# A change to a kernel

A Trainium2 kernel in raw Bass. Each change is traced through the code before it is run; then its result is given, and at the end why.

## The inputs

From the reference program:

~~~python
kernel_name = 'mk_gps_d2_gnn_r8_e9a270'
~~~

The reference program's inputs, by name, type and shape:

~~~text
x: float32 [1250, 512]
src: int32 [21250]
dst: int32 [21250]
L0_gnn_Wl1: float32 [512, 512]
L0_gnn_bl1: float32 [512]
L0_gnn_Wr1: float32 [512, 512]
L0_gnn_Wl2: float32 [512, 512]
L0_gnn_bl2: float32 [512]
L0_gnn_Wr2: float32 [512, 512]
L0_mix_Wq: float32 [512, 512]
L0_mix_Wk: float32 [512, 512]
L0_mix_Wv: float32 [512, 512]
L0_mix_W1: float32 [512, 512]
L0_mix_W2: float32 [512, 512]
L0_ffn_Wg: float32 [512, 8]
L0_ffn_bg: float32 [8]
L0_ffn_W1: float32 [8, 512, 256]
L0_ffn_b1: float32 [8, 256]
L0_ffn_W2: float32 [8, 256, 512]
L0_ffn_b2: float32 [8, 512]
L1_gnn_W1: float32 [512, 1024]
L1_gnn_b1: float32 [1024]
L1_gnn_W2: float32 [1024, 512]
L1_gnn_b2: float32 [512]
L1_mix_W_qk: float32 [1024, 512]
L1_ffn_ln_g: float32 [512]
L1_ffn_ln_b: float32 [512]
L1_ffn_Wq: float32 [512, 512]
L1_ffn_Wk: float32 [512, 512]
L1_ffn_Wv: float32 [512, 512]
L1_ffn_Wo: float32 [512, 512]
L1_ffn_qn_g: float32 [64]
L1_ffn_kn_g: float32 [64]
L1_ffn_gate_W: float32 [512, 8]
L1_ffn_gate_b: float32 [8]
L1_ffn_W1: float32 [8, 512, 256]
L1_ffn_b1: float32 [8, 256]
L1_ffn_W2: float32 [8, 256, 512]
L1_ffn_b2: float32 [8, 512]
~~~

## The kernel

This version passes the check below. Parts that the changes do not touch are left out, as marked.

~~~python
from contextlib import ExitStack
import concourse.bass as bass
from concourse import mybir
F32 = mybir.dt.float32
F32R = mybir.dt.float32r
BF16 = mybir.dt.bfloat16
F16 = mybir.dt.float16
I32 = mybir.dt.int32
ALU = mybir.AluOpType
ACT = mybir.ActivationFunctionType
AX_X = mybir.AxisListType.X
N = 1250
D = 512
TILE = 125
NT = N // TILE
FB = D // 128
CH = [(0, 500), (500, 500), (1000, 250)]
E = 8
HID = 256
HEADS, DH = 8, 64
# ... lines 21 to 24 left out
LASTWIN = N - WIN
# ... lines 26 to 29 left out
def build(nc, x, src, dst, L0_gnn_Wl1, L0_gnn_bl1, L0_gnn_Wr1, L0_gnn_Wl2, L0_gnn_bl2, L0_gnn_Wr2,
# ... lines 31 to 37 left out
    with ctx:
        def at(name, shape, dt, offset):
            return nc.alloc_sbuf_tensor_at(name, shape, dt, offset=offset)
# ... lines 41 to 59 left out
        SLOT = 20480
        S = [A0 + 50016 + SLOT * k for k in range(6)]
        WA0 = S[5] + SLOT
        WB0 = WA0 + 16384
        M0 = WB0 + 16384
        CNTB = at("CNTB", [128, N], F32, M0)
        ident = at("ident", [128, 128], F32, M0 + 5024)
        identb = at("identb", [128, 128], BF16, M0 + 5536)
        causal = at("causal", [125, 125], BF16, M0 + 5792)
        m = M0 + 6048
        LNS = [at(f"LNS{r}", [125, 16], F32, m + 64 * r) for r in range(2)]
# ... lines 71 to 79 left out
        xnT = Pair("xnT", [128, FB, N], S[2], SLOT)
# ... lines 81 to 93 left out
        WA = Pair("WA", [128, FB, D], WA0)
        WB = Pair("WB", [128, FB, D], WB0)
        ctxp = Pair("ctx", [128, FB, D], A0)
        kT = [at(f"kT{r}", [128, N], F32, A0 + 16384 + 5024 * r) for r in range(2)]
# ... lines 98 to 103 left out
        AT = at("AT", [125, NT, N], F32R, A0)
        AT32 = at("AT32", [125, NT, N], F32, A0)
# ... lines 106 to 108 left out
        grpI = at("grpI", [GROUPS, N], I32, e0 + 2048)
        srcR = at("srcR", [85, 2, 125], F32, e0 + 7072)
        dstR = at("dstR", [85, 2, 125], F32, e0 + 8096)
        grpR = at("grpR", [GROUPS, N], F32, e0 + 9120)
# ... lines 113 to 120 left out
        iota = at("iota", [125, N], F16, e1)
        iotaw = at("iotaw", [125, WIN], F16, e1 + 2528)
        onesR = at("onesR", [125, 128], F32R, e0 + 2048)
        ohs = [at(f"ohs{r}", [125, N], BF16, e1 + 7808 + 2528 * r) for r in range(NOH)]
# ... lines 125 to 131 left out
        hT = Pair("hT", [128, FB, N], S[4], SLOT)
        inv0 = at("inv0", [128, N], F32, S[4])
        INVB = at("INVB", [128, N], F32, WB0)
        sc = [at(f"sc{r}", [128, 500], F32, WB0 + 5024 + 2016 * r) for r in range(2)]
        xw = [at(f"xw{r}", [125, D], F32, WA0 + 2048 * r) for r in range(WIDE)]
        xnw = [at(f"xnw{r}", [125, D], F32, WA0 + 8192 + 2048 * r) for r in range(2)]
        BIAS = 32
        acc = at("acc", [125, NT, D], F32, S[0])
        hE = [Pair(f"hE{r}", [128, 2, N], S[4 + r], 10016) for r in range(2)]
        W1P = [Pair(f"mW1{r}", [128, FB, HID], (WA0, WB0)[r]) for r in range(2)]
        W2P = [Pair(f"mW2{r}", [128, 2, D], (WA0, WB0)[r] + 8192) for r in range(2)]
# ... lines 143 to 153 left out
        gT = [Pair(f"gT{s}", [E, N], (S[5], A0)[s], 5024) for s in range(2)]
# ... lines 155 to 160 left out
        kv = Pair("kv", [128, FB, D], S[5])
        xq = [at(f"xq{r}", [125, D], F32, S[5] + 16384 + 2048 * r) for r in range(2)]
        q2 = [Pair(f"q2_{r}", [128, FB, QC], S[1] + 8064 * r, 4032) for r in range(2)]
        zT = Pair("zT", [128, FB, N], S[2], SLOT)
        h1T = Pair("h1T", [128, FB, N], S[1], lo_at=S[5])
        y3 = Pair("y3", [125, NT, D], S[4], lo_at=S[0])
        xg = [at(f"xg{r}", [125, D], F32, (S[1], S[1] + 2048, S[1] + 16384, S[1] + 18432)[r]) for r in range(WIDE)]
        xnA = [at(f"xnA{r}", [125, D], F32, S[1] + 4096 + 2048 * r) for r in range(2)]
        xnB = [at(f"xnB{r}", [125, D], F32, S[1] + 8192 + 2048 * r) for r in range(2)]
        b2B = at("b2B", [125, D], F32, S[1] + 12288)
        gt_ = at("gt", [125, D], F32, S[1] + 14336)
        hxT = Pair("hxT", [128, FB, N], S[2], SLOT)
        QA = at("QA", [128, HEADS, N], F32R, A0)
        QA32 = AsF32(QA)
        KA = at("KA", [128, HEADS, N], F32R, S[0])
        KA32 = AsF32(KA)
        KLO = at("KLO", [128, FB, N], F32R, S[4])
        V32 = at("V32", [125, NT, D], F32, S[5])
        V = Pair("V", [125, NT, D], S[2], SLOT)
# ... lines 180 to 190 stand in the diff
        negm = at("negm", [125, NT, 2], F32, XA + 9344)
        ones64 = at("ones64", [125, DH], F32, XA + 9440)
        maskall = at("maskall", [125, 125], BF16, XA + 9696)
        OT32 = at("OT32", [128, FB, N], F32, S[5])
        OT = at("OT", [128, FB, 2, N], F32R, A0)
        yT = Pair("yT", [128, FB, N], S[2], SLOT)
        def dram(name, shape):
            return nc.dram_tensor(name, shape, F32, kind="Internal").ap()
        torch_w = {"Wl1": L0_gnn_Wl1, "Wr1": L0_gnn_Wr1, "Wl2": L0_gnn_Wl2, "Wr2": L0_gnn_Wr2,
                   "Wqk0": L1_mix_W_qk[0:D, :], "Wqk1": L1_mix_W_qk[D:2 * D, :]}
        WT = {k: dram("WT_" + k, (D, D)) for k in torch_w}
        xa = dram("x_mixed", (N, D))
        xb = dram("x_r2", (N, D))
        xc = dram("x_one", (N, D))
        xd = dram("x_two", (N, D))
        xe = dram("x_mix1", (N, D))
        xf = dram("x_three", (N, D))
        def sem(name):
            return ctx.enter_context(nc.semaphore(name))
        filled = [sem(f"filled{b}") for b in range(BANKS)]
        drained = [sem(f"drained{b}") for b in range(BANKS)]
        hi_done = sem("hi_done")
# ... lines 213 to 239 left out
        iota_ready = sem("iota_ready")
        wg_hi, wg_ready = sem("wg_hi"), sem("wg_ready")
        lg_less, lg_exp, gate_ready = sem("lg_less"), sem("lg_exp"), sem("gate_ready")
        hid_done, hid_hi, hid_ready = sem("hid_done"), sem("hid_hi"), sem("hid_ready")
        w_in = [[sem(f"w{m + 1}_in{r}") for m in range(2)] for r in range(2)]
        w_hi = [sem(f"w{m + 1}_hi") for m in range(2)]
        w_ready = [sem(f"w{m + 1}_ready") for m in range(2)]
        bias_placed = sem("bias_placed")
        x2_sum, xn2_lo = sem("x2_sum"), sem("xn2_lo")
        k_min, k_exped, k_hi, k_ready, k_used = (sem(n) for n in ("k_min", "k_exped", "k_hi", "k_ready", "k_used"))
        q_min, q_exped, q_hi, q_ready = (sem(n) for n in ("q_min", "q_exped", "q_hi", "q_ready"))
        kacc_done, self_loops = sem("kacc_done"), sem("self_loops")
        xs_whole, xs_scaled, xs_hi, xs_ready = (sem(n) for n in ("xs_whole", "xs_scaled", "xs_hi", "xs_ready"))
        z_hi, z_ready = sem("z_hi"), sem("z_ready")
        h1_hi, h1_ready = sem("h1_hi"), sem("h1_ready")
        y3_hi, y3_ready = sem("y3_hi"), sem("y3_ready")
        b2_in, x3_sum = sem("b2_in"), sem("x3_sum")
        hx_hi, hx_ready = sem("hx_hi"), sem("hx_ready")
        v_hi, v_ready = sem("v_hi"), sem("v_ready")
# ... lines 259 to 264 stand in the diff
        place, uses = {}, [0] * BANKS
        def plan(key, bank_):
            uses[bank_] += 1
            assert key not in place
            place[key] = (bank_, uses[bank_])
        ring_at = [0]
        def plan_ring(keys, ring=tuple(range(BANKS))):
            for key in keys:
                plan(key, ring[ring_at[0] % len(ring)])
                ring_at[0] += 1
        WORK = [("wt", w, ib) for w in ("k", "2") for ib in range(FB)] + [("vec",)]
        WORK += [("mi", b) for b in range(FB)] + [("g", b) for b in range(FB)]
        WORK += [("wt", "q", ib) for ib in range(FB)]
        def work_after(i):
            return WORK[2 * i:2 * i + 2] if i < NT - 1 else WORK[2 * i:]
        for i in range(NT):
            plan_ring([("xt", 0, i)] + work_after(i))
        for b in range(FB + 1):
            if b == 0:
# ... lines 284 to 355 left out
        NQ = N // QC
# ... lines 357 to 370 left out
            if i >= 3:
                plan_ring([("pv", i - 3)])
        HX = [(f, c) for f in range(FB) for c in range(3)]
        PIECES = [(a, i, q) for i in range(NT) for a in range(2) for q in range(i // 4 + 1)]
        def piece_width(i, q):
            return min(4, i + 1 - 4 * q) * TILE
        def pieces_of(i):
            return [("mx", 0, *p) for p in PIECES if p[1] == i]
        def max_work(b):
            return [("mx", b, *p) for p in PIECES] + [("mt", b, c) for c in range(3)]
        for w in ("q", "k"):
            for i in range(NT + 1):
                if i < NT:
                    plan_ring([("p" + w, i)])
                if i >= 1:
                    plan_ring([("t" + w, i - 1)])
                if w == "k" and i >= 3:
                    plan_ring(pieces_of(i - 3))
        plan_ring(pieces_of(NT - 2) + pieces_of(NT - 1) + [("mt", 0, c) for c in range(3)])
# ... lines 390 to 395 stand in the diff
        def valid(c, j):
            o, w = CH[c]
            return (2 * TILE if TILE * j - o >= 2 * TILE else 0), w
        def chunk_after(g):
            if g >= LAG:
                b, c, a, j = STEPS[g - LAG]
                if a == 1 and j == last_key(c):
                    return (b, c)
            return None
        ring_at[0] = 0
        ov_no = [0]
        between = []
        for g in range(len(STEPS) + LAG):
            if g < len(STEPS):
                plan(("sT", g), g % 3)
                if g % PER_PAIR == 0 and STEPS[g][0] + 1 < FB:
                    between = max_work(STEPS[g][0] + 1)
            if g >= LAG:
                b, c, a, j = STEPS[g - LAG]
# ... lines 415 to 425 left out
        def bank(key):
            return PS[:, place[key][0], :]
        def completed(eng, key, later=0):
            b, n = place[key]
            eng.wait_ge(filled[b], later + n)
        def carried(eng, key, later=0):
            b, n = place[key]
            eng.wait_ge(drained[b], later + n)
        def drain(ins, key):
            ins.then_inc(drained[place[key][0]], 1)
        def natural(w):
            return w.rearrange("(b p) n -> p b n", p=128)
        def row(v, parts=TILE):
            return v.rearrange("(a n) -> a n", a=1).broadcast_to((parts, v.shape[0]))
# ... lines 440 to 464 left out
        act_his, dve_los = [], []
        block = ctx.enter_context(nc.Block())
        @block.sync
        def _(sp):
# ... lines 469 to 474 left out
            def load_vectors():
# ... lines 476 to 481 left out
                for name, v in (("qn_g", L1_ffn_qn_g), ("kn_g", L1_ffn_kn_g)):
                    for h in range(2):
                        sp.dma_start(vecs[COL[name]:COL[name] + 1, h * DH:(h + 1) * DH],
# ... lines 485 to 513 left out
            for i in range(NT + 1):
# ... lines 515 to 523 left out
                if i >= 1:
                    carried(sp, ("mo", i - 1))
                    sp.dma_start(xav[i - 1], xt_[(i - 1) % 2][:]).then_inc(x_out[(i - 1) % 2], 16)
                    for _, name, ib in torch_after(i - 1):
                        if ib == FB - 1:
                            store_transpose(names.index(name))
# ... lines 530 to 541 left out
            def load_transposed(name):
                n = names.index(name)
# ... lines 544 to 631 left out
            completed(sp, ("sT", 2 * PER_PAIR - 1))
# ... lines 633 to 646 left out
        def _(pool):
            steps = [0]
            def link(ins):
                steps[0] += 1
                ins.then_inc(pool_step, 1)
                pool.wait_ge(pool_step, steps[0])
            link(pool.memset(ident[:], 0.0))
            pool.affine_select(out=ident[:], in_=ident[:], compare_op=ALU.not_equal, fill=1.0, base=0,
# ... lines 655 to 661 left out
            link(pool.tensor_copy(identb[:], ident[:]))
            def rounded(pair):
                was = pair.lo32[:]
                none = zero[0:was.shape[0], 0:1].broadcast_to((was.shape[0], was.shape[1] * was.shape[2]))\
# ... lines 666 to 677 left out
            link(pool.iota(iota[:], pattern=[[1, N]], base=0, channel_multiplier=0,
# ... lines 679 to 693 left out
            def split_gate_weights(s):
                pool.wait_ge(moe_in[s], 48)
                for n, pair in enumerate((WgP[s], b2P[s])):
# ... lines 697 to 727 left out
                    x_plus_acc(0, i + 2)
                pool.wait_ge(ln_hi, NT + i + 1)
                pool.tensor_tensor(xn2.lo[:, i, :], xnm[i % 2][:], xn2.hi32[:, i, :], ALU.subtract)\
                    .then_inc(xn2_lo, 1)
            split("Wqk1")
            pool.wait_ge(xn2_lo, NT)
            completed(pool, ("xt", 2, NT - 1))
            for i in range(NT - WIDE, NT):
                x_stored(pool, ("xm0", i))
            pool.memset(kacc[:], 0.0).then_inc(kacc_done, 1)
            for i in range(NT):
                if i == 1:
                    split("Wqk0")
                carried(pool, ("k2", i))
                pool.wait_ge(kacc_done, i + 1)
                pool.tensor_tensor(kacc[:], kacc[:], kx[i % 3][:], ALU.add).then_inc(kacc_done, 1)
            completed(pool, ("kv", FB - 1))
            for i in range(NT):
                pool.tensor_tensor(xn2.lo32[:, i, :], xn2.hi32[:, i, :], xn2.lo[:, i, :].bitcast(F32), ALU.add)\
                    .then_inc(xs_whole, 1)
# ... lines 748 to 753 stand in the diff
                pool.wait_ge(v_hi, i + 1)
                pool.tensor_tensor(V.lo[:, i, :], V32[:, i, :], V.hi32[:, i, :], ALU.subtract).then_inc(v_ready, 1)
            wo_work = [(part, kb) for kb in range(FB) for part in ("hi", "lo")]
            def split_wo(n):
                part, kb = wo_work[n]
                if part == "hi":
                    pool.wait_ge(wo_in, 16)
                    pool.tensor_tensor(Wo.hi[:, kb, :], Wo.lo32[:, kb, :], zero[:, 0:1].broadcast_to((128, D)),
                                       ALU.add).then_inc(wo_hi, 1)
                else:
                    pool.wait_ge(wo_hi, kb + 1)
                    pool.tensor_tensor(Wo.lo[:, kb, :], Wo.lo32[:, kb, :], Wo.hi32[:, kb, :], ALU.subtract)\
                        .then_inc(wo_ready, 1)
            for g, (b, c, a, j) in enumerate(STEPS):
                carried(pool, ("sT", g))
                off, w = valid(c, j)
                if j == 0:
                    if (b, c) != (0, 0):
                        completed(pool, ("ss", *((b, c - 1) if c else (b - 1, 2))))
                    pool.tensor_tensor(sacc[a][:, 0:w], P[g % NP][:, 0:w], zero[0:TILE, 0:1].broadcast_to((TILE, w)),
                                       ALU.add).then_inc(p_added, 1)
                else:
                    pool.wait_ge(p_added, g)
                    pool.tensor_tensor(sacc[a][:, off:w], sacc[a][:, off:w], P[g % NP][:, off:w], ALU.add)\
# ... lines 778 to 785 left out
        def _(act):
            def hi(key, dst_, src_):
                completed(act, key)
                act_his.append(key)
                act.activation(dst_, src_, ACT.Copy).then_inc(hi_done, 1)
            def ln_sqrt(s, i):
                n = lnno[(s, i)]
                st = LNS[n % 2]
                act.wait_ge(ln_var, n + 1)
                act.activation(st[:, 9:10], st[:, 8:9], ACT.Sqrt).then_inc(ln_std, 1)
# ... lines 796 to 799 left out
            def work_hi(key):
# ... lines 801 to 803 left out
                elif key[0] == "mi":
                    b = key[1]
                    act.wait_ge(mi_sum, b + 1)
                    act.activation(MI.hi[:, b, :], MI.lo32[:, b, :], ACT.Copy).then_inc(mi_hi, 1)
# ... lines 808 to 810 left out
            for i in range(NT + 1):
                if i + 1 < NT:
                    ln_sqrt(0, i + 1)
                if i < NT:
                    act.wait_ge(ln_xnf, i + 1)
                    act.activation(xn.hi[:, i, :], xnf[i % 2][:], ACT.Copy).then_inc(ln_hi, 1)
# ... lines 817 to 820 left out
            def k_exp(b):
# ... lines 822 to 825 left out
                for c, (o, w) in enumerate(CH):
# ... lines 827 to 830 left out
            for b in range(FB + 1):
                if b + 1 < FB:
                    k_exp(b + 1)
                if b < FB:
# ... lines 835 to 842 left out
                    drain(act.activation(c1f[:], bank(("c1", b)), ACT.Copy), ("c1", b))
                    hi(("c1t", b), c1[b % 2].hi[:], bank(("c1t", b)).rearrange("p (c d) -> p c d", c=FB))
                if b > 0:
                    carried(act, ("cx", b - 1))
                    act.activation(ctxp.hi[:, b - 1, :], cxt[:], ACT.Copy).then_inc(cx_hi, 1)
# ... lines 848 to 855 left out
            for i in range(NT):
                if i + 1 < NT:
                    q_exp(i + 1)
                for key in torch_after(i):
                    _, name, ib = key
                    n = names.index(name)
# ... lines 862 to 864 left out
                    drain(act.activation(wout[n % 2][:, ib, :], bank(key), ACT.Copy), key)
# ... lines 866 to 904 left out
            for f in range(FB):
                for c, (o, w) in enumerate(CH):
# ... lines 907 to 911 left out
            for f in range(FB):
                for c, (o, w) in enumerate(CH):
# ... lines 914 to 926 left out
            def acc_starts(s):
                for c, (o, w) in enumerate(CH):
                    hi(("gt", s, c), gT[s].hi[:, o:o + w], bank(("gt", s, c))[0:E, 0:w])
                for i in range(NT):
                    key = ("ac", s, i)
                    completed(act, key)
                    drain(act.activation(acc[:, i, :], bank(key)[0:TILE, :], ACT.Copy), key)
            def hidden(s, e, e_, later, func):
                act.wait_ge(bias_placed, e_ + (E * s + 1))
                for f in range(2):
                    if f == 1 and e == 0:
                        gate_exp(s)
                    for c, (o, w) in enumerate(CH):
# ... lines 940 to 953 left out
            for i in range(NT + 1):
                if i + 1 < NT:
                    ln_sqrt(2, i + 1)
                if i < NT:
                    act.wait_ge(ln_xnf, lnno[(2, i)] + 1)
                    act.activation(xn2.hi[:, i, :], xnm[i % 2][:], ACT.Copy).then_inc(ln_hi, 1)
                if i >= 1:
                    ln_T_hi(2, i - 1, xnT)
            for i in range(NT):
# ... lines 963 to 967 left out
                act.activation(kp[i % 2].hi[:], kx[i % 3][:], ACT.Copy).then_inc(k_hi, 1)
# ... lines 969 to 975 left out
            def q_his(g, f):
                carried(act, ("q2", g, f))
                act.activation(q2[g % 2].hi[:, f, :], q2[g % 2].lo32[:, f, :], ACT.Copy).then_inc(q_hi, 1)
            for g in range(NQ):
# ... lines 980 to 984 left out
                for i in (2 * g, 2 * g + 1):
                    act.wait_ge(xs_scaled, i + 1)
                    act.activation(xn2.hi[:, i, :], xn2.lo32[:, i, :], ACT.Copy).then_inc(xs_hi, 1)
            for n, (f, c) in enumerate(HX):
                o, w = CH[c]
                carried(act, ("z", f, c))
                act.activation(zT.hi[:, f, o:o + w], zT.lo32[:, f, o:o + w], ACT.Copy).then_inc(z_hi, 1)
            x_stored(act, ("xq", NT - 2))
            x_stored(act, ("xq", NT - 1))
            for hf in range(2):
                for f, c in HX:
                    o, w = CH[c]
# ... lines 997 to 1002 left out
                    act.activation(h1T.hi[:, f, o:o + w], h1T.lo32[:, f, o:o + w], ACT.Copy).then_inc(h1_hi, 1)
                for i in range(NT):
                    key = ("yy", hf, i)
                    if hf == 0:
                        completed(act, key)
                        drain(act.activation(y3.lo32[:, i, :], bank(key)[0:TILE, :], ACT.Copy,
                                             scale=dinc[:, i:i + 1]), key)
                    else:
                        carried(act, key)
                        act.activation(y3.hi[:, i, :], y3.lo32[:, i, :], ACT.Copy).then_inc(y3_hi, 1)
            def gained(i):
                key = ("xt", 4, i)
                completed(act, key)
                sl = slice(i * TILE, (i + 1) * TILE)
# ... lines 1017 to 1022 left out
                act.activation(hxT.hi[:, :, sl], hxT.lo32[:, :, sl], ACT.Copy).then_inc(hx_hi, 1)
            def v_out(i):
                completed(act, ("pv", i))
                drain(act.activation(V32[:, i, :], bank(("pv", i))[0:TILE, :], ACT.Copy), ("pv", i))
# ... lines 1027 to 1047 left out
            even, odd = slice(0, HEADS, 2), slice(1, HEADS, 2)
            up, down = slice(0, DH), slice(DH, 2 * DH)
            def transposed(w, i):
                return bank(("t" + w, i))[:, 0:FB * TILE].rearrange("p (b n) -> p b n", b=FB)
            for s, (w, dst_, gain) in enumerate((("q", QA, "qn_g"), ("k", KA, "kn_g"))):
                g_ = ccol[:, COL[gain]:COL[gain] + 1]
                squares(s, w, 0)
                roots(s, 0)
                for i in range(NT):
                    if i + 1 < NT:
                        squares(s, w, i + 1)
                        roots(s, i + 1)
                    key = ("t" + w, i)
                    sl = slice(i * TILE, (i + 1) * TILE)
                    completed(act, key)
                    t_ = transposed(w, i)
                    act.activation(dst_[up, even, sl], t_[up], ACT.Copy, scale=g_[up])
                    act_his.append(key)
                    act.activation(dst_[down, odd, sl], t_[down], ACT.Copy, scale=g_[down]).then_inc(hi_done, 1)
                    if w == "k":
                        act.wait_ge(hi_done, len(act_his))
                        act.activation(KA[down, even, sl], KA32[up, even, sl], ACT.Copy)
                        act.activation(KA[up, odd, sl], KA32[down, odd, sl], ACT.Copy).then_inc(k_twice, 1)
            def used_by_v(eng, g):
                b, c, a, j = STEPS[g]
                if j == last_key(c):
# ... lines 1074 to 1089 stand in the diff
                drain(act.activation(P[g % NP][:, off:w], bank(key)[0:TILE, off:w], ACT.Exp), key)
                carried(act, key)
                if g >= NPT:
                    used_by_v(act, g - NPT)
                act.activation(PT[g % NPT].hi[:, off:w], P[g % NP][:, off:w], ACT.Copy).then_inc(p_hi, 1)
                if (b, c) != (0, 0) and (a, j) == (1, 1):
                    out_hi(3 * b + c - 1)
            out_hi(len(CHUNKS) - 1)
            for f, c in WO:
                o, w = CH[c]
                hi(("wo", f, c), yT.hi[:, f, o:o + w], bank(("wo", f, c))[:, 0:w])
            hiddens(1, ACT.Gelu_apprx_tanh)
        @block.vector
        def _(dve):
            steps = [0]
            def link(ins):
                steps[0] += 1
                ins.then_inc(dve_step, 1)
                dve.wait_ge(dve_step, steps[0])
            def lo(key, dst_, src_, hi_):
                dve_los.append(key)
                dve.wait_ge(hi_done, len(dve_los))
                drain(dve.tensor_tensor(dst_, src_, hi_, ALU.subtract), key)
            def ln_stats(s, i, x_):
                n = lnno[(s, i)]
                st = LNS[n % 2]
                if n >= 2:
                    dve.wait_ge(ln_xnf, n - 1)
                link(dve.bn_stats(st[:, 0:6], x_))
                link(dve.bn_aggr(st[:, 6:8], st[:, 0:6]))
                dve.tensor_scalar(st[:, 8:9], st[:, 7:8], EPS, None, ALU.add).then_inc(ln_var, 1)
            def ln_norm(s, i, x_, xnf_):
                n = lnno[(s, i)]
                st = LNS[n % 2]
                dve.wait_ge(ln_std, n + 1)
                link(dve.reciprocal(st[:, 10:11], st[:, 9:10]))
                dve.tensor_scalar(xnf_, x_, st[:, 6:7], st[:, 10:11], ALU.subtract, ALU.mult).then_inc(ln_xnf, 1)
            def ln_T_lo(s, i, T):
                key = ("xt", s, i)
                sl = slice(i * TILE, (i + 1) * TILE)
                lo(key, T.lo[:, :, sl], bank(key)[:, 0:FB * TILE].rearrange("p (b n) -> p b n", b=FB), T.hi32[:, :, sl])
            def work_lo(key):
# ... lines 1132 to 1138 left out
                elif key[0] == "mi":
# ... lines 1140 to 1143 left out
                    sl = slice(b * 128, (b + 1) * 128)
                    dve.tensor_tensor(MI.lo32[:, b, sl], MI.lo32[:, b, sl], ident[:], ALU.add).then_inc(mi_sum, 1)
# ... lines 1146 to 1168 left out
            def k_maxs(b):
                o_ = 8 * (b % 2)
                for c, (o, w) in enumerate(CH):
# ... lines 1172 to 1214 left out
            def edge_rows():
# ... lines 1216 to 1221 left out
                for a in range(2):
                    dve.tensor_scalar(gD[:, a * GROUPS:(a + 1) * GROUPS], ident[0:GROUPS, 0:GROUPS], gst[:, a:a + 1],
                                      None, ALU.mult).then_inc(idx_f, 1)
            def edge_windows():
# ... lines 1226 to 1248 left out
                dve.tensor_tensor(rel[:].rearrange("p (g t) -> p g t", g=GROUPS),
                                  wB[:, 0:GROUPS].rearrange("p (g a) -> p g a", a=1).broadcast_to((TILE, GROUPS, GT)),
# ... lines 1251 to 1288 left out
            def add_group(g, half, w):
# ... lines 1290 to 1292 left out
                ps = PS[0:TILE, 3 * half:3 * half + 3, :].rearrange("p b (j w) -> p (b j) w", w=WIN)[:, 0:NT, :]
# ... lines 1294 to 1307 left out
            with dve.Else():
# ... lines 1309 to 1324 left out
                dve.tensor_copy(AT32[:, :, LASTWIN:N],
                                PS[0:TILE, 0:3, :].rearrange("p b (j w) -> p (b j) w", w=WIN)[:, 0:NT, :])\
                    .then_inc(all_taken, 1)
            for c, (o, w) in enumerate(CH):
# ... lines 1329 to 1348 left out
            for f in range(FB):
                for c, (o, w) in enumerate(CH):
# ... lines 1351 to 1385 left out
            def over(a):
                return a.rearrange("p (t a) -> p t a", a=1).broadcast_to((TILE, NT, E))
            def logits_less_max(s):
                bias_to_place(s, 0, 0)
                bias_to_place(s, 1, 1)
                for c, (o, w) in enumerate(CH):
# ... lines 1392 to 1397 left out
                bg_ = bgB[s][:].rearrange("p (a e) -> p a e", a=1).broadcast_to((TILE, NT, E))
# ... lines 1399 to 1407 left out
            def gate_transposed(s):
                for c, (o, w) in enumerate(CH):
# ... lines 1410 to 1415 left out
            def hidden_parts(s, e, e_, later):
                h = hE[e % 2]
                for n, (f, c) in enumerate([(f, c) for f in range(2) for c in range(3)]):
                    o, w = CH[c]
# ... lines 1420 to 1449 left out
            io_ = iota8[:].rearrange("p (a e) -> p a e", a=1).broadcast_to((TILE, NT, E))
# ... lines 1451 to 1477 left out
            with dve.If(fit == 1):
                for j in range(NT):
                    sl = slice(j * TILE, (j + 1) * TILE)
                    ins = dve.tensor_tensor(AT[:, j, sl], AT[:, j, sl].bitcast(F32), ident[0:TILE, 0:TILE], ALU.add)
                ins.then_inc(self_loops, 1)
            with dve.Else():
                for j in range(NT):
                    sl = slice(j * TILE, (j + 1) * TILE)
                    ins = dve.tensor_tensor(AT32[:, j, sl], AT32[:, j, sl], ident[0:TILE, 0:TILE], ALU.add)
# ... lines 1487 to 1552 left out
            for n, (f, c) in enumerate(HX):
                o, w = CH[c]
# ... lines 1555 to 1560 left out
            for hf in range(2):
                for n, (f, c) in enumerate(HX):
                    o, w = CH[c]
# ... lines 1564 to 1577 left out
            def hx_lo(i):
                sl = slice(i * TILE, (i + 1) * TILE)
# ... lines 1580 to 1607 left out
            def unit_sums(s, i):
# ... lines 1609 to 1612 left out
                link(dve.tensor_reduce(cols[0:TILE, c:c + 8], sqr[i % 2][:].rearrange("p (h d) -> p h d", h=HEADS),
                                       AX_X, ALU.add))
                dve.tensor_scalar(cols[0:TILE, c:c + 8], cols[0:TILE, c:c + 8], 1e-12, (1.0, 1.0 / DH)[s], ALU.add,
                                  ALU.mult).then_inc(unit_sum, 1)
            def unit_norm(s, w, i):
# ... lines 1618 to 1625 left out
                drain(dve.tensor_tensor(unit[i % 2][:].rearrange("p (h d) -> p h d", h=HEADS),
                                        bank(("p" + w, i))[0:TILE, :].rearrange("p (h d) -> p h d", h=HEADS),
                                        r.rearrange("p (h a) -> p h a", a=1).broadcast_to((TILE, HEADS, DH)),
                                        ALU.mult), ("p" + w, i))
            def max_part(key):
                b = key[1]
                if key[0] == "mx":
                    _, b, a, i, q = key
                    completed(dve, key)
                    ins = dve.tensor_reduce(chmax[:, a, i, q:q + 1], bank(key)[0:TILE, 0:piece_width(i, q)], AX_X,
                                            ALU.max)
                    drain(ins, key)
                    if key == ("mx", b, *PIECES[-1]):
                        carried(dve, key)
                        if b > 0:
                            completed(dve, ("mt", b - 1, 2))
                        dve.tensor_reduce(negm[:].rearrange("p t a -> p a t"), chmax[:], AX_X, ALU.max,
                                          negate=True).then_inc(max_found, 1)
                else:
                    _, b, c = key
                    o, w = CH[c]
                    completed(dve, key)
                    rows_ = slice(32 * b, 32 * b + 2)
                    dve.wait_ge(max_found, b + 1)
                    drain(dve.tensor_copy(rowmax[rows_, o:o + w], bank(key)[0:2, 0:w]), key)
            even, odd = slice(0, HEADS, 2), slice(1, HEADS, 2)
            up, down = slice(0, DH), slice(DH, 2 * DH)
            completed(dve, ("a3", NT - 1))
            dve.memset(chmax[:], -3e38).then_inc(att_ready, 1)
            for s, (w, gain) in enumerate((("q", "qn_g"), ("k", "kn_g"))):
                g_ = ccol[:, COL[gain]:COL[gain] + 1]
                unit_sums(s, 0)
                unit_norm(s, w, 0)
                for i in range(NT):
                    if i + 1 < NT:
                        unit_sums(s, i + 1)
                        unit_norm(s, w, i + 1)
                    key = ("t" + w, i)
                    sl = slice(i * TILE, (i + 1) * TILE)
                    t_ = bank(key)[:, 0:FB * TILE].rearrange("p (b n) -> p b n", b=FB)
                    dve_los.append(key)
                    dve.wait_ge(hi_done, len(dve_los))
                    if w == "q":
                        outs = (QA[down, even, sl], QA[up, odd, sl])
                        ins = (QA32[up, even, sl], QA32[down, odd, sl])
                    else:
                        outs = (KLO[up, :, sl], KLO[down, :, sl])
                        ins = (KA32[up, even, sl], KA32[down, odd, sl])
                    for a in range(2):
                        half = (up, down)[a]
                        last = dve.scalar_tensor_tensor(out=outs[a], in0=t_[half], scalar=g_[half], in1=ins[a],
                                                        op0=ALU.mult, op1=ALU.subtract)
                    drain(last, key)
                    if w == "k" and i >= 2:
                        dve.wait_ge(att_ready, 1)
                        for key in pieces_of(i - 2):
                            max_part(key)
            def out_lo(n):
                b, c = n // 3, n % 3
                o, w = CH[c]
                dve.wait_ge(ot_hi, n + 1)
                dve.tensor_tensor(OT[:, b, 1, o:o + w], OT32[:, b, o:o + w], OT[:, b, 0, o:o + w].bitcast(F32),
                                  ALU.subtract).then_inc(ot_ready, 1)
            def chunk_out(b, c):
                o, w = CH[c]
                completed(dve, ("ss", b, c))
                if (b, c) == (0, 0):
                    dve.wait_ge(v_ready, NT)
                drain(dve.reciprocal(OT32[:, b, o:o + w], bank(("ss", b, c))[:, 0:w]), ("ss", b, c))
                carried(dve, ("ss", b, c))
                for a, half in enumerate((up, down)):
                    key = ("ov", b, c, a)
                    completed(dve, key)
                    drain(dve.tensor_tensor(OT32[half, b, o:o + w], OT32[half, b, o:o + w], bank(key)[half, 0:w],
                                            ALU.mult), key)
                carried(dve, ("ov", b, c, 0))
                carried(dve, ("ov", b, c, 1))
                dve.memset(cols[:, 36:37], 0.0).then_inc(ot_whole, 1)
            completed(dve, ("tk", NT - 1))
# ... lines 1705 to 1715 stand in the diff
            for g, (b, c, a, j) in enumerate(STEPS):
                off, w = valid(c, j)
                if g % PER_PAIR == 0 and b + 1 < FB:
                    between = max_work(b + 1)
                if asked:
                    max_part(asked.pop())
                if between and not chunk_after(g - 1):
                    asked.append(between.pop(0))
                dve.wait_ge(p_hi, g + 1)
                dve.tensor_tensor(PT[g % NPT].lo[:, off:w], P[g % NP][:, off:w], PT[g % NPT].hi32[:, off:w],
                                  ALU.subtract).then_inc(p_ready, 1)
                if (b, c) != (0, 0) and (a, j) == (1, 2):
                    out_lo(3 * b + c - 1)
                if chunk_after(g):
                    chunk_out(*chunk_after(g))
            chunk_out(FB - 1, 2)
            out_lo(3 * FB - 1)
            for f, c in WO:
                o, w = CH[c]
# ... lines 1735 to 1742 left out
        def _(pe):
# ... lines 1744 to 1756 left out
            al = slice(None)
            def blk(b, w=128):
                return slice(b * w, (b + 1) * w)
            def product(key, out_, pairs):
                for n, (l, r) in enumerate(pairs):
                    ins = mm3(out_, l, r, n == 0, n == len(pairs) - 1)
                done(ins, key)
            def ln_T(s, i, xnf_):
                pe.wait_ge(ln_xnf, lnno[(s, i)] + 1)
                o = opened(("xt", s, i))
                for b in range(FB):
                    ins = pe.transpose(o[:, blk(b, TILE)], xnf_[:, blk(b)], ident[0:TILE, 0:TILE])
# ... lines 1769 to 1772 left out
            def w_block_T(w, raw_, ib):
                o = opened(("wt", w, ib))
                for ob in range(FB):
                    ins = pe.transpose(o[:, blk(ob)], raw_[:, ob, blk(ib)], ident[:])
                done(ins, ("wt", w, ib))
            def work(key):
# ... lines 1779 to 1784 left out
                elif key[0] == "vec":
                    pe.wait_ge(vecs_in, 16 * 10)
                    done(pe.transpose(opened(key)[:, 0:54], vecs[:], ident[0:54, 0:54]), key)
# ... lines 1788 to 1809 left out
            def k_block(b):
                for c, (o, w) in enumerate(CH):
                    product(("k", b, c), opened(("k", b, c))[:, 0:w],
                            [(of(WA, al, kb, blk(b)), of(xnT, al, kb, slice(o, o + w))) for kb in range(FB)])
            k_block(0)
            for b in range(FB + 1):
                if b + 1 < FB:
                    k_block(b + 1)
                if b < FB:
                    for c in range(3):
                        carried(pe, ("k", b, c))
                    for q in range(3):
                        o = opened(("kt", b, q))
                        for t in range(min(4, NT - 4 * q)):
                            ins = pe.transpose(o[0:TILE, blk(t)], kT[b % 2][:, blk(4 * q + t, TILE)], ident[:])
# ... lines 1825 to 1832 left out
                    for cb in range(FB):
                        ins = pe.transpose(o[:, blk(cb)], c1f[:, blk(cb)], ident[:])
# ... lines 1835 to 1839 left out
            def edge_columns():
# ... lines 1841 to 1843 left out
                for a, rows in enumerate((srcR, dstR)):
                    for h in range(2):
                        ins = pe.transpose(o[0:TILE, 170 * a + 85 * h:170 * a + 85 * h + 85], rows[:, h, :], ident[0:85, 0:85])
# ... lines 1847 to 1854 left out
            for i in range(NT):
                if i + 1 < NT:
                    q_tile(i + 1)
                for _, name, ib in torch_after(i):
                    n = names.index(name)
# ... lines 1860 to 1864 left out
                for b in range(FB):
                    ins = pe.transpose(o[:, blk(b, TILE)], qe[i % 2][:, blk(b)], ident[0:TILE, 0:TILE])
# ... lines 1867 to 1880 left out
            def tile_counts(half, os, od, first, last):
                for j in range(NT):
                    o_ = PS[0:TILE, 3 * half + j // 4, blk(j % 4)]
# ... lines 1884 to 1886 left out
            def in_degrees(counts, ones):
                for c, (o_, w_) in enumerate(CH):
# ... lines 1889 to 1892 left out
            def group_counts(g, half):
                pe.wait_ge(window_free, g + 1)
                pe.wait_ge(dst_ready, g + 1)
                for t in range(GT):
                    pe.wait_ge(src_ready, g * GT + (t + 1))
                    tile_counts(half, ohs[(half * GT + t) % NOH], ohd[half][:, t, :], t == 0, t == GT - 1)\
# ... lines 1899 to 1923 left out
            for i in range(NT):
                ins = pe.transpose(o[0:TILE, i:i + 1], CNTB[0:1, blk(i, TILE)], ident[0:1, 0:1])
# ... lines 1926 to 1931 left out
            for f in range(FB):
                for c, (o, w) in enumerate(CH):
                    product(("r1", f, c), opened(("r1", f, c))[:, 0:w],
                            [(of(WB, al, kb, blk(f)), of(xnT, al, kb, slice(o, o + w))) for kb in range(FB)])
            def counts_moving(key, p, f, c, fast_):
                o, w = CH[c]
# ... lines 1938 to 1990 left out
            def gate_logits(s, T):
                pe.wait_ge(wg_ready, 2 * s + 1)
                for c, (o, w) in enumerate(CH):
                    key = ("lt", s, c)
                    product(key, opened(key)[0:E, 0:w],
                            [(of(WgP[s], al, kb, al), of(T, al, kb, slice(o, o + w))) for kb in range(FB)])
# ... lines 1997 to 2000 left out
                for i in range(NT):
                    ins = pe.transpose(o[0:TILE, E * i:E * i + E], gT[s].lo32[:, blk(i, TILE)], ident[0:E, 0:E])
                done(ins, ("lg", s))
                hidden_products(s, 0, 0, 0, T, (1,))
            def gates_and_biases(s):
                pe.wait_ge(gate_ready, s + 1)
                for q, (o_, w_) in enumerate(CH):
                    o = opened(("gt", s, q))
                    for t in range(w_ // TILE):
                        ins = pe.transpose(o[0:E, blk(t, TILE)], gate[:, o_ // TILE + t, :], ident[0:TILE, 0:TILE])
# ... lines 2011 to 2017 left out
            def hidden_products(s, e, e_, later, T, halves=(0, 1)):
                pe.wait_ge(w_ready[0], e_ + (E * s + 1))
                w1 = W1P[1 - e % 2]
                for f in halves:
                    for c, (o, w) in enumerate(CH):
                        key = ("hd", s, e, f, c)
                        product(key, opened(key, later)[:, 0:w],
                                [(of(w1, al, kb, blk(f)), of(T, al, kb, slice(o, o + w))) for kb in range(FB)])
# ... lines 2026 to 2103 left out
            for hf in range(2):
                unit_split(pe, "gW1" + "ab"[hf])
                for f, c in HX:
                    o, w = CH[c]
                    product(("h1", hf, f, c), opened(("h1", hf, f, c))[:, 0:w],
                            [(of(WB, al, kb, blk(f)), of(zT, al, kb, slice(o, o + w))) for kb in range(FB)])
# ... lines 2110 to 2128 left out
            def scores_for_max(key):
                if key[0] == "mx":
# ... lines 2131 to 2136 left out
                    ins = pe.matmul(o[:, 0:even_w], QA[:, h, blk(i, TILE)], KA[:, h, 500 * q:500 * q + even_w],
# ... lines 2138 to 2141 left out
                else:
                    _, b, c = key
                    o_, w_ = CH[c]
                    pe.wait_ge(max_found, b + 1)
                    o = opened(key)
                    for t in range(w_ // TILE):
                        ins = pe.transpose(o[0:2, blk(t, TILE)], negm[:, o_ // TILE + t, :], ident[0:TILE, 0:TILE])
                    done(ins, key)
            pe.wait_ge(hx_ready, NT)
            for w, unit_, W in (("q", "aWq", WA), ("k", "aWk", WB)):
                unit_split(pe, unit_)
                for i in range(NT + 1):
                    if i < NT:
                        product(("p" + w, i), opened(("p" + w, i))[0:TILE, :],
                                [(of(hxT, al, kb, blk(i, TILE)), of(W, al, kb, al)) for kb in range(FB)])
                    if i >= 1:
                        key = ("t" + w, i - 1)
                        carried(pe, ("p" + w, i - 1))
                        o = opened(key)
                        for b in range(FB):
                            ins = pe.transpose(o[:, blk(b, TILE)], unit[(i - 1) % 2][:, blk(b)], ident[0:TILE, 0:TILE])
                        done(ins, key)
                    if w == "k" and i >= 3:
                        carried(pe, ("tq", NT - 1))
                        pe.wait_ge(k_twice, i - 1)
                        for key in pieces_of(i - 3):
# ... lines 2168 to 2184 stand in the diff
                    ins = pe.matmul(o[:, d:d + TILE], causal[:], identb[0:TILE, 0:TILE], start=False, stop=True)
                done(ins, key)
            def product_with_v(g):
                b, c, a, j = STEPS[g]
                off, w = valid(c, j)
                key = ("ov", b, c, a)
                pe.wait_ge(p_ready, g + 1)
                pe.wait_ge(v_ready, j + 1)
                o = opened(key) if j == 0 else bank(key)
                ins = mm3(o[:, off:w], of(V, al, j, blk(b)), of(PT[g % NPT], al, slice(off, w)), j == 0,
                          j == last_key(c))
                if j < last_key(c):
                    ins.then_inc(pt_used, 1)
                    return
                done(ins, key)
                if a == 0:
                    return
                pe.wait_ge(p_added, g + 1)
                o = opened(("ss", b, c))
                for a_ in range(2):
                    ins = pe.matmul(o[DH * a_:DH * a_ + DH, 0:w], ones64[:], sacc[a_][:, 0:w], start=True, stop=True)
                done(ins, ("ss", b, c))
            pe.wait_ge(k_twice, NT)
            carried(pe, ("tk", NT - 1))
# ... lines 2209 to 2214 stand in the diff
                    for c_ in range(3):
                        carried(pe, ("mt", b, c_))
                    if b + 1 < FB:
                        between = max_work(b + 1)
                scores(g)
                if g >= LAG:
                    product_with_v(g - LAG)
                if between and not chunk_after(g - 1):
                    scores_for_max(between.pop(0))
            for g in range(len(STEPS) - LAG, len(STEPS)):
                product_with_v(g)
            pe.wait_ge(wo_ready, FB)
            for f, c in WO:
                o, w = CH[c]
                if f == 0:
                    pe.wait_ge(ot_ready, 3 * FB - 2 + c)
                product(("wo", f, c), opened(("wo", f, c))[:, 0:w],
                        [(of(Wo, al, kb, blk(f)), (OT[:, kb, 0, o:o + w], OT[:, kb, 1, o:o + w])) for kb in range(FB)])
            for f, c in HX:
# ... lines 2234 to 2239 left out
        assert act_his == dve_los
# ... lines 2241 to 2245 left out
def kernel(**inputs):
# ... lines 2247 to 2256 left out
    args.append(nc.dram_tensor("out_0_dram", (N, D), _mybir.dt.float32, kind="ExternalOutput").ap())
# ... lines 2258 to 2260 left out
~~~

## The check

Each version is built for the chip and then run in the instruction-level simulator with its race detector on. The run must end, and the outputs must be finite and agree with the reference within bounds. A version can fail by a data race, a semaphore race, a deadlock, NaN or inf, wrong values, a read of memory that it has not written, or a refusal by the build. The simulator fills memory that was never written with NaN and refuses most reads of bytes that still belong to an earlier tile.

## Change 1, to the kernel above

~~~diff
--- before.py
+++ after.py
@@ -180,11 +180,12 @@
         sqr = [at(f"sqr{r}", [125, D], F32, A0 + 40000 + 2048 * r) for r in range(2)]
         unit = [at(f"unit{r}", [125, D], F32, A0 + 44096 + 2048 * r) for r in range(2)]
         XA, XB = A0 + 40000, WB0
-        sel = at("sel", [128, 2, 128], F32R, XA)
+        sel = at("sel", [128, HEADS, 128], F32R, XA)
         rowmax = at("rowmax", [128, N], F32R, M0)
-        sacc = [at(f"sacc{a}", [125, 500], F32, XA + 1024 + 2016 * a) for a in range(2)]
-        NP, NPT = 8, 4
+        sacc = [at(f"sacc{a}", [125, 500], F32, XA + 4096 + 2016 * a) for a in range(2)]
+        NP, NPT = 4, 4
         P = [at(f"P{r}", [125, 500], F32, WA0 + 2016 * r) for r in range(NP)]
+        QZ = [at(f"QZ{r}", [128, 2, 500], F32R, WA0 + 2016 * NP + 4000 * r) for r in range(2)]
         Wo = Pair("Wo", [128, FB, D], S[0])
         PT = [Pair(f"PT{r}", [125, 500], XB + 4032 * r, 2016) for r in range(NPT)]
         chmax = at("chmax", [125, 2, NT, 3], F32, XA + 9088)
@@ -259,6 +260,7 @@
         squared, unit_sum, unit_root, unit_done = (sem(n) for n in ("squared", "unit_sum", "unit_root", "unit_done"))
         k_twice = sem("k_twice")
         att_ready, max_found = sem("att_ready"), sem("max_found")
+        qz_zero, qz_ready = sem("qz_zero"), sem("qz_ready")
         p_hi, p_ready, p_added, pt_used = sem("p_hi"), sem("p_ready"), sem("p_added"), sem("pt_used")
         wo_in, wo_hi, wo_ready = sem("wo_in"), sem("wo_hi"), sem("wo_ready")
         ot_whole, ot_hi, ot_ready = sem("ot_whole"), sem("ot_hi"), sem("ot_ready")
@@ -390,6 +392,8 @@
         STEPS = [(b, c, a, j) for b in range(FB) for c in range(3) for a in range(2)
                  for j in range((CH[c][0] + CH[c][1]) // TILE)]
         PER_PAIR = len(STEPS) // FB
+        CHUNKS = [(b, c) for b in range(FB) for c in range(3)]
+        OPENS = [g for g, st in enumerate(STEPS) if st[2] == 0 and st[3] == 0]
         LAG = 3
         def last_key(c):
             return (CH[c][0] + CH[c][1]) // TILE - 1
@@ -748,6 +752,11 @@
             for name in ("gW1a", "gW2a", "gW1b", "gW2b", "aWv", "aWq", "aWk"):
                 split(name)
             completed(pool, ("pk", NT - 1))
+            for r in range(2):
+                link(pool.memset(QZ[r][DH:128, 0, :].bitcast(F32), 0.0))
+                link(pool.memset(QZ[r][0:DH, 1, :].bitcast(F32), 0.0))
+            pool.memset(rowmax[:].bitcast(F32), 0.0).then_inc(qz_zero, 1)
+            pool.wait_ge(qz_zero, 1)
             none = zero[0:TILE, 0:1].broadcast_to((TILE, D))
             for i in range(NT):
                 pool.tensor_tensor(V.hi[:, i, :], V32[:, i, :], none, ALU.add).then_inc(v_hi, 1)
@@ -1074,16 +1083,28 @@
                     completed(eng, ("ov", b, c, a))
                 else:
                     eng.wait_ge(pt_used, sum(st[3] < last_key(st[1]) for st in STEPS[:g + 1]))
-            CHUNKS = [(b, c) for b in range(FB) for c in range(3)]
             def out_hi(n):
                 b, c = CHUNKS[n]
                 o, w = CH[c]
                 act.wait_ge(ot_whole, n + 1)
                 act.activation(OT[:, b, 0, o:o + w], OT32[:, b, o:o + w], ACT.Copy).then_inc(ot_hi, 1)
+            def q_alone(n):
+                b, c = CHUNKS[n]
+                o, w = CH[c]
+                if n >= 2:
+                    completed(act, ("sT", OPENS[n - 1] - 1))
+                for a, half in enumerate((up, down)):
+                    ins = act.activation(QZ[n % 2][half, a, 0:w], QA32[half, 2 * b + a, o:o + w], ACT.Copy)
+                ins.then_inc(qz_ready, 1)
+            completed(act, ("pk", NT - 1))
+            act.wait_ge(hi_done, len(act_his))
+            q_alone(0)
             for g, (b, c, a, j) in enumerate(STEPS):
                 key = ("sT", g)
                 off, w = valid(c, j)
                 completed(act, key)
+                if g in OPENS and OPENS.index(g) + 1 < len(OPENS):
+                    q_alone(OPENS.index(g) + 1)
                 if g >= NP:
                     act.wait_ge(p_ready, g - NP + 1)
                     act.wait_ge(p_added, g - NP + 1)
@@ -1705,11 +1726,11 @@
             dve.memset(ones64[:], 1.0)
             dve.memset(maskall[:], -1e30)
             for b in range(FB):
-                rows_ = slice(32 * b, 32 * b + 2)
-                ins = dve.tensor_copy(sel[rows_, :, :],
-                                      ident[rows_, 32 * b:32 * b + 2].rearrange("p (a n) -> p a n", n=1)
-                                      .broadcast_to((2, 2, 128)))
+                ins = dve.tensor_copy(sel[:, 2 * b:2 * b + 2, :],
+                                      ident[:, 32 * b:32 * b + 2].rearrange("p (a n) -> p a n", n=1)
+                                      .broadcast_to((128, 2, 128)))
             ins.then_inc(att_ready, 1)
+            dve.wait_ge(qz_zero, 1)
             for key in pieces_of(NT - 2) + pieces_of(NT - 1) + [("mt", 0, c) for c in range(3)]:
                 max_part(key)
             between, asked = [], []
@@ -2168,17 +2189,18 @@
                             scores_for_max(key)
             def scores(g):
                 b, c, a, j = STEPS[g]
-                h, hi_rows = 2 * b + a, slice(DH * a, DH * a + DH)
+                h = 2 * b + a
                 q0 = CH[c][0]
                 off, w = valid(c, j)
                 key = ("sT", g)
                 o = opened(key)[0:TILE]
                 qs = slice(q0 + off, q0 + w)
                 pe.matmul(o[:, off:w], KA[:, h, blk(j, TILE)], QA[:, h, qs], start=True, stop=False)
-                pe.matmul(o[:, off:w], KLO[hi_rows, b, blk(j, TILE)], QA[hi_rows, h, qs], start=False, stop=False)
+                n = CHUNKS.index((b, c))
+                pe.wait_ge(qz_ready, n + 1)
+                pe.matmul(o[:, off:w], KLO[:, b, blk(j, TILE)], QZ[n % 2][:, a, off:w], start=False, stop=False)
                 d = TILE * j - q0
-                rows_ = slice(32 * b, 32 * b + 2)
-                ins = pe.matmul(o[:, off:w], sel[rows_, a, 0:TILE], rowmax[rows_, qs], start=False, stop=d < 0)
+                ins = pe.matmul(o[:, off:w], sel[:, h, 0:TILE], rowmax[:, qs], start=False, stop=d < 0)
                 if d >= 0:
                     if d > off:
                         pe.matmul(o[:, off:d], maskall[:], identb[0:TILE, 0:TILE], start=False, stop=False)
@@ -2209,6 +2231,7 @@
             for key in pieces_of(NT - 2) + pieces_of(NT - 1) + [("mt", 0, c) for c in range(3)]:
                 scores_for_max(key)
             pe.wait_ge(att_ready, 2)
+            pe.wait_ge(qz_zero, 1)
             between = []
             for g, (b, c, a, j) in enumerate(STEPS):
                 if g % PER_PAIR == 0:
~~~

### Trace

1. The hunks, in order.
 - Layout: `sel` grows from [128, 2, 128] to [128, HEADS, 128] F32R at XA. `sacc` moves from XA + 1024 to XA + 4096. NP drops from 8 to 4. The new `QZ[0..1]`, [128, 2, 500] F32R, sits at WA0 + 8064 + 4000*r.
 - Semaphores: `qz_zero` and `qz_ready` are new.
 - `CHUNKS` moves up, and `OPENS` lists the first step of each chunk.
 - Pool: it zeroes half of each `QZ` plane and all of `rowmax`, then signals `qz_zero`.
 - Scalar queue: `q_alone(n)` copies the head's high rows from QA into `QZ[n % 2]`.
 - DVE: `sel` is built over 128 partitions per pair, and the queue then waits on `qz_zero`.
 - PE: the second and third score matmuls read all 128 partitions of KLO, `QZ`, `sel` and `rowmax`, and the queue waits on `qz_zero` and `qz_ready`.

2. Space. `sel` takes 8*128*4 = 4096 bytes, XA..XA+4096. `sacc` takes XA+4096..XA+8112, below `chmax` at XA+9088. P takes 4*2016 = 8064 bytes, and QZ ends at WA0+16064, under WB0 = WA0+16384. Nothing new overlaps a live neighbour among the printed lines.

3. Older tenants of those bytes. `sel` lies over `sqr`, whose last reader is DVE's linked reduce. DVE writes `sel` only after `completed(dve, ("tk", NT - 1))`. `sacc` lies over `unit`, last read by the "tk" transposes on PE. Pool writes `sacc` only after `carried(pool, ("sT", g))`, and sT comes later on PE, where matmuls complete in program order. `QZ` lies over the WA weights, used by the "pq" products. Pool and the scalar queue both wait for `("pk", NT - 1)`, which comes later on PE. These all hold.

4. Is every byte of `QZ` written before PE reads it? Plane 0 has rows 64..127 zeroed by Pool and rows 0..63 written by `q_alone` with a = 0; plane 1 is the mirror. The last memset follows linked ones and increments `qz_zero`; PE has `pe.wait_ge(qz_zero, 1)` and `pe.wait_ge(qz_ready, n + 1)`. Columns 0:w are written per chunk, and the matmul reads off:w. Covered.

5. Are the values right? QA's high part of an even head is in `up` and of an odd head in `down`, which matches `half` for a = 0 and 1. KLO's other half meets zeros, so the product equals the former 64-row one. `sel[:, 2b+a, :]` copies identity column 32b+a, so it picks only row 32b+a of `rowmax`. The other rows are zero or finite, so they add nothing.

6. Does the source of `q_alone` have an order? `act.wait_ge(hi_done, len(act_his))` covers every QA high write. DVE's low writes go to the opposite partitions. That read is safe.

7. Reuse of `QZ[n % 2]`. For n = 2 the wait is on sT OPENS[1]-1 = 7, the last step of chunk 0, the buffer's previous user. The call is made at g = OPENS[1] = 8, after sT 8 has completed, so it cannot stall. For a middle n the pattern repeats, and the last call is n = 11. PE at chunk k needs `qz_ready` k+1, given while chunk k-1 is opening. No cycle appears.

8. Does NP = 4 deadlock? The scalar queue at g waits for `p_ready` and `p_added` at g-3, that is, for step g-4. At a chunk's first step g0, Pool waits for "ss" of the previous chunk, issued in PE iteration g0+2. That needs sT g0-1 drained and `p_ready`, `p_added` at g0, all satisfied by steps up to g0-1. The scalar queue meets that Pool step only at g0+4. `used_by_v(act, g - NPT)` already held it to a distance of 4. No cycle.

9. Zeroing against the first `rowmax` writes. Before the wait on `qz_zero`, DVE does only "mx" pieces (those of i-2 up to tile 7). The "mt" copies into `rowmax` come after `dve.wait_ge(qz_zero, 1)`. Ordered.

10. Now the widened read: `rowmax[:, qs]` covers all partitions, where the old code read `rowmax[32b:32b+2]`. Who writes `rowmax` during the steps of pair b? DVE does, through `drain(dve.tensor_copy(rowmax[rows_, o:o + w], ...))` with `rows_` = 32(b+1).. for pair b+1, since `between = max_work(b + 1)`. Do the columns meet in time?

11. Run pair 0. PER_PAIR = 2*(4+8+10) = 44. `max_work(1)` holds 36 "mx" pieces (18 tile-and-q pairs times two) plus three "mt". PE pops one per step except where `chunk_after(g - 1)` is set: g-4 = 7 gives g = 11, and g-4 = 23 gives g = 27. So 39 pops fill steps 0..40 without those two, and the "mt" pops for c = 0, 1, 2 fall at g = 38, 39, 40.

12. Steps 24..43 are chunk 2, queries 1000:1250, with off = 0. After issuing ("mt", 1, 2) at g = 40, PE runs `scores(41)`, `scores(42)` and `scores(43)`, each reading `rowmax[0:128, 1000:1250]`. DVE takes that "mt" at the start of its iteration 41 and writes `rowmax[32:34, 1000:1250]`. Partitions 32 and 33 of those columns are in both accesses.

13. Is there an order? DVE's copy waits for the "mt" transposes, so it follows sT 40 and earlier, but nothing there refers to sT 41..43. In the other direction, PE's `carried(pe, ("mt", b, c_))` is met only at g = 44. In between, `scores(41..43)` need only bank drains of sT 38..40 by the scalar queue and `qz_ready` 3. `product_with_v(38..40)` at iterations 41..43 wait at most for `p_ready` 41, while DVE's copy comes before `p_ready` 42. `p_added` is Pool's and does not involve DVE's copy. So these reads and the write are unordered. The Trainium skill's overview calls unsynced concurrent access to the same memory by independent engines a real hazard. Zero weights in `sel` hide the value but not the access.

14. Other columns: "mt" c = 0 and 1 write 0:1000, which chunk 2 does not read, and the next pair waits at its start. Pairs 1 and 2 repeat the clash: their pops also skip offset 3, so the last pop falls at offset 41 and `scores` at offsets 42 and 43 clash.

15. One remaining place: the memsets write F32R storage through `bitcast(F32)`. Zero is exact in either form. How a builder check might treat that the Trainium skill does not say.

16. Weighing: layout, values, `QZ` ordering and progress all close. The full-height read of `rowmax` against DVE's copy for the next pair has no ordering wait on any schedule. The forecast is a data race on `rowmax` partitions 32..33, columns 1000:1250, late in pair 0.

Verdict before the run: it fails with a data race (chance of passing: 6 in 100).

### Result

The version failed with a data race.

~~~text
RaceCondition: Single-core race (core 0)
WRITE(rowmax_283) without proper synchronization with prior op READ(rowmax_283) which is PE instruction #7548, but this WRITE is only synchronized with PE instructions through #7532.
Prior Instruction I-17333 :  PE Matmult out=[dt.float32@PS_set+512:[[4096, 125], [1, 250]]] in=[dt.float32r@rowmax_283_set+1000:[[1250, 128], [1, 250]], dt.float32r@sel_282_set+128:[[1024, 128], [1, 125]]] start_tensor_calc=False stop_tensor_calc=False tile_size=(128, 128) tile_position=(0, 0) 
Current Instruction I-8007 : DVE TensorCopy wait:S[max_found]>=2 out=[dt.float32r@rowmax_283_set+41000:[[1250, 2], [1, 250]]] in=[dt.float32@PS_set+1536:[[4096, 2], [1, 250]]]  update:S[drained3]++1
~~~

## Trying a fix

Steps 10 to 13 found it. The WRITE is DVE's ("mt", 1, 2) copy, `max_found` >= 2; the READ, PE #7548, is past #7532. Only c = 2 shares columns; waiting at c = 0 would deadlock through `p_ready`. That copy must wait for the pair's last sT.

~~~diff
--- before.py
+++ after.py
@@ -1669,4 +1669,6 @@
                     rows_ = slice(32 * b, 32 * b + 2)
                     dve.wait_ge(max_found, b + 1)
+                    if b > 0 and c == 2:
+                        completed(dve, ("sT", PER_PAIR * b - 1))
                     drain(dve.tensor_copy(rowmax[rows_, o:o + w], bank(key)[0:2, 0:w]), key)
             even, odd = slice(0, HEADS, 2), slice(1, HEADS, 2)
~~~

The copy into columns 1000:1250 now follows sT 43, 87 or 131, the last read of the old pair. The risk is a deadlock. DVE stops at offset 41 or 42, having given `p_ready` for every earlier step; PE reaches the last scores needing only products through offset 39, and the scalar queue's drain of offset 40 needs offset 36. The full-height reads and both other column ranges stay ordered, so a pass is likely unless another fault was hidden. Chance of passing: 88 in 100.

The patched version passed the check.

The run confirms that the added wait orders the copy behind the last scores of the earlier pair and that no second fault of the checked kinds lay behind it; the patched version was not run on a chip. The patch cures the fault and keeps the full-height reads. In each of pairs 0 to 2 it gives up the overlap of that copy, and of the DVE work queued behind it, with those scores. PE could instead issue ("mt", b, 2) after them, which no run tested.

## Why change 1 failed

A write needs an order after every earlier read of the same words by another engine. The rule comes from the check's message; the Trainium skill's overview likewise calls unsynced concurrent access a real hazard. Before the change, PE read only the current pair's two rows of `rowmax` and DVE wrote the next pair's, so the two never met.

Whether a chip is harmed is unclear: `sel` is zero on rows 32 and 33 for pair 0's heads, so finite old or new words add nothing.

The trace in hindsight. The forecast before the first run was right, by the real cause. Steps 10 to 13 decided it. Step 9 is false where it says DVE before the `qz_zero` wait does only "mx" pieces "(those of i-2 up to tile 7)": it also runs `unit_sums`, `unit_norm`, the low writes and the memsets and `sel` copies; none of these printed lines writes `rowmax`, so its conclusion stands. The failing run stopped at the race and left the progress argued in steps 7 and 8 untested beyond pair 0; the patched version keeps that layout, NP = 4 included, and ran to the end.

To carry over. When a matmul's operand is widened to all partitions with zero weights on the extra rows, look for any engine that writes those rows, in the columns that the matmul reads, with no order between that write and the matmul; the zeros mask a finite value, not the access.
